# Padding and constant fills divided between the Vector and Pool engines, with their semaphores and waits, in a fused attention plus FFN kernel

A Trainium2 kernel in raw Bass, reviewed for correctness before it was run.

## The reference

~~~python
import numpy as np
import jax
import jax.numpy as jnp
def _softmax(x, axis=-1):
    return jax.nn.softmax(x, axis=axis)
def _gelu(x):
    return jax.nn.gelu(x, approximate=True)
def _silu(x):
    return jax.nn.silu(x)
def _sigmoid(x):
    return jax.nn.sigmoid(x)
def _layernorm(x, axis=-1, eps=1e-05):
    m = jnp.mean(x, axis=axis, keepdims=True)
    v = jnp.var(x, axis=axis, keepdims=True)
    return (x - m) / jnp.sqrt(v + eps)
def _scatter_add(tgt, idx, src, axis=0):
    return tgt.at[idx].add(src)
def _segment_sum(src, seg, n):
    return jax.ops.segment_sum(src, seg, n)
kernel_name = 'mk_seq_postln_d1_jaxref_r8_6379e1'
def setup_inputs(seed: int=0):
    np.random.seed(seed)
    _w = jnp.asarray
    def _L0_attn_setup():
        import jax, jax.numpy as jnp
        import numpy as np
        B, S, D_MODEL = (4, 256, 128)
        NUM_HEADS, HEAD_DIM = (16, 64)
        EPS = 1e-06
        key = jax.random.key(seed)
        ks = jax.random.split(key, 6)
        hd = NUM_HEADS * HEAD_DIM
        scale_in = 1.0 / np.sqrt(D_MODEL)
        scale_hd = 1.0 / np.sqrt(hd)
        return {'x': jax.random.normal(ks[0], (B, S, D_MODEL), dtype=jnp.float32), 'w_q': jax.random.normal(ks[1], (D_MODEL, hd), dtype=jnp.float32) * scale_in, 'w_k': jax.random.normal(ks[2], (D_MODEL, hd), dtype=jnp.float32) * scale_in, 'w_v': jax.random.normal(ks[3], (D_MODEL, hd), dtype=jnp.float32) * scale_in, 'w_proj': jax.random.normal(ks[4], (hd, D_MODEL), dtype=jnp.float32) * scale_hd, 'b_proj': jax.random.normal(ks[5], (D_MODEL,), dtype=jnp.float32) * 0.01, 'ln_gamma': jnp.ones((D_MODEL,), dtype=jnp.float32), 'ln_beta': jnp.zeros((D_MODEL,), dtype=jnp.float32)}
    _L0_attn_in = _L0_attn_setup()
    def _L0_ffn_setup():
        import jax, jax.numpy as jnp
        import numpy as np
        DIM = 128
        HIDDEN = 384
        SCALE = 1.0 / 127.0
        def _dequant(w_int, dtype):
            return w_int.astype(dtype) * jnp.asarray(SCALE, dtype)
        key = jax.random.key(seed)
        k_x, k_g, k_u, k_d = jax.random.split(key, 4)
        x = jax.random.normal(k_x, (4, 256, DIM), dtype=jnp.float32)
        w_gate = jax.random.randint(k_g, (HIDDEN, DIM), -127, 128, dtype=jnp.int32)
        w_up = jax.random.randint(k_u, (HIDDEN, DIM), -127, 128, dtype=jnp.int32)
        w_down = jax.random.randint(k_d, (DIM, HIDDEN), -127, 128, dtype=jnp.int32)
        return {'x': x, 'w_gate': w_gate, 'w_up': w_up, 'w_down': w_down}
    _L0_ffn_in = _L0_ffn_setup()
    _d = {'L0_attn_x': _L0_attn_in['x'], 'L0_attn_w_q': _L0_attn_in['w_q'], 'L0_attn_w_k': _L0_attn_in['w_k'], 'L0_attn_w_v': _L0_attn_in['w_v'], 'L0_attn_w_proj': _L0_attn_in['w_proj'], 'L0_attn_b_proj': _L0_attn_in['b_proj'], 'L0_attn_ln_gamma': _L0_attn_in['ln_gamma'], 'L0_attn_ln_beta': _L0_attn_in['ln_beta'], 'L0_ffn_w_gate': _L0_ffn_in['w_gate'], 'L0_ffn_w_up': _L0_ffn_in['w_up'], 'L0_ffn_w_down': _L0_ffn_in['w_down']}
    _x0 = _d['L0_attn_x']
    _d['L0_attn_x'] = jax.random.normal(jax.random.fold_in(jax.random.key(seed), 1), (4, 1024, 128), dtype=_x0.dtype)
    del _x0
    return _d
def reference(L0_attn_x, L0_attn_w_q, L0_attn_w_k, L0_attn_w_v, L0_attn_w_proj, L0_attn_b_proj, L0_attn_ln_gamma, L0_attn_ln_beta, L0_ffn_w_gate, L0_ffn_w_up, L0_ffn_w_down):
    def _L0_attn_ref(x, w_q, w_k, w_v, w_proj, b_proj, ln_gamma, ln_beta):
        import jax, jax.numpy as jnp
        import numpy as np
        B, S, D_MODEL = (4, 256, 128)
        NUM_HEADS, HEAD_DIM = (16, 64)
        EPS = 1e-06
        def split_heads(t):
            b, s, _ = t.shape
            return t.reshape(b, s, NUM_HEADS, HEAD_DIM).transpose(0, 2, 1, 3)
        q = split_heads(x @ w_q)
        k = split_heads(x @ w_k)
        v = split_heads(x @ w_v)
        scale = HEAD_DIM ** (-0.5)
        attn = jnp.einsum('bnqd,bnkd->bnqk', q, k) * scale
        attn = jax.nn.softmax(attn, axis=-1)
        o = jnp.einsum('bnqk,bnkd->bnqd', attn, v)
        o = o.transpose(0, 2, 1, 3).reshape(x.shape[0], x.shape[1], NUM_HEADS * HEAD_DIM)
        y = o @ w_proj + b_proj + x
        mean = jnp.mean(y, axis=-1, keepdims=True)
        var = jnp.var(y, axis=-1, keepdims=True)
        y = (y - mean) * jax.lax.rsqrt(var + EPS) * ln_gamma + ln_beta
        return y
    def _L0_ffn_ref(x, w_gate, w_up, w_down):
        import jax, jax.numpy as jnp
        import numpy as np
        DIM = 128
        HIDDEN = 384
        SCALE = 1.0 / 127.0
        def _dequant(w_int, dtype):
            return w_int.astype(dtype) * jnp.asarray(SCALE, dtype)
        wg = _dequant(w_gate, x.dtype)
        wu = _dequant(w_up, x.dtype)
        wd = _dequant(w_down, x.dtype)
        gate = jnp.einsum('bsd,hd->bsh', x, wg)
        up = jnp.einsum('bsd,hd->bsh', x, wu)
        h = jax.nn.silu(gate) * up
        return jnp.einsum('bsh,dh->bsd', h, wd)
    x = L0_attn_x
    x = _layernorm(x + _L0_attn_ref(x, L0_attn_w_q, L0_attn_w_k, L0_attn_w_v, L0_attn_w_proj, L0_attn_b_proj, L0_attn_ln_gamma, L0_attn_ln_beta), axis=-1)
    x = _layernorm(x + _L0_ffn_ref(x, L0_ffn_w_gate, L0_ffn_w_up, L0_ffn_w_down), axis=-1)
    return x
_drawn_inputs = setup_inputs
def setup_inputs(seed=0):
    import zlib
    import numpy as np
    out = dict(_drawn_inputs(seed))
    spreads = {'L0_attn_ln_gamma': (1.0, 0.2), 'L0_attn_ln_beta': (0.0, 0.1)}
    factors = {'L0_attn_b_proj': 6.191}
    for name, (base, spread) in spreads.items():
        noise = np.random.default_rng([zlib.crc32(name.encode()), seed]).standard_normal(out[name].shape)
        drawn = base * np.exp(spread * noise) if base else spread * noise
        out[name] = jnp.asarray(drawn.astype(out[name].dtype))
    for name, factor in factors.items():
        out[name] = (out[name] * factor).astype(out[name].dtype)
    return out
~~~

## The kernel before

This version failed with a data race:

~~~text
RaceCondition: Serialization hazard (Pool instruction with Q7 core 4 writing SBUF partitions 64-79 then Pool instruction with Q7 core 0 writing SBUF partitions 64-79): the earlier instruction is Pool instruction #9 and engine Pool is only synchronized with Pool instructions through #8 when the current instruction issues; two Q7 cores both reading, or both writing, the same 16 SBUF partitions at the same time can corrupt data and hang the Pool engine (seen on trn2 hardware). Make the Pool engine wait for the earlier instruction's completion before it issues the current one.
Earlier instruction:
I-303 :  PL TensorScalarAffineSelect out=[dt.float16@neg_ident_set:[[128, 128], [1, 128]]] in=[R[Pool_val_-1082130432_304], dt.float16@neg_ident_set:[[128, 128], [1, 128]]] base=0 pattern=[[-1, 128]] channel_multiplier=1 compare_op=AluOpType.not_equal fill_value=nan  update:S[made]++1
Current instruction:
I-306 :  PL Memset out=[dt.float16@k_h100_set+65536:[[1024, 64], [1, 1024]]] mode=Const constant=15360  update:S[padded]++1
~~~

~~~python
from contextlib import ExitStack
import concourse.bass as bass
from concourse import mybir
F32 = mybir.dt.float32
F16 = mybir.dt.float16
I32 = mybir.dt.int32
ALU = mybir.AluOpType
ACT = mybir.ActivationFunctionType
AX_X = mybir.AxisListType.X
ROWS = (slice(0, 64), slice(64, 128))
def attention_ffn_program(nc, x, w_q, w_k, w_v, w_proj, b_proj, ln_gamma, ln_beta, w_gate, w_up, w_down, out):
    B, S, D = x.shape
    HD = w_q.shape[1]
    HIDDEN = w_gate.shape[0]
    DH = 64
    T = B * S
    TILES = T // 128
    KT = S // 128
    PB = HD // 128
    PAIRS = B * PB
    HB = HIDDEN // 128
    GROUP = 512
    GT = GROUP // 128
    GROUPS = T // GROUP
    RING = 4
    W_SCALE = 64.0
    Q_SCALE = DH ** -0.5 / W_SCALE
    MAXJ = 2 * KT * 2
    assert D == 128 and S == 1024 and DH * 2 == 128 and PB == 8
    with ExitStack() as ctx:
        def sb(name, shape, dt):
            return ctx.enter_context(nc.sbuf_tensor(name, shape, dt))
        def sem(name):
            return ctx.enter_context(nc.semaphore(name))
        x_tok = sb("x_tok", [128, T], F32)
        y_tok = sb("y_tok", [128, T], F32)
        x_split = sb("x_split", [128, B, 2, S], F16)
        w_split = sb("w_split", [128, PB, 6, 128], F16)
        wp_all = sb("wp_all", [128, PB, D], F32)
        x_slot = sb("x_slot", [128, 2, S], F16)
        w_slot = [sb(f"w_slot{s}", [128, 6, 128], F16) for s in range(2)]
        wp_slot = [sb(f"wp_slot{s}", [128, D], F32) for s in range(2)]
        q_hh = [[sb(f"q_hh{s}{h}", [128, S], F16) for h in range(2)] for s in range(2)]
        q_lm = [[sb(f"q_lm{s}{h}", [128, S], F16) for h in range(2)] for s in range(2)]
        k_hl = [[sb(f"k_hl{s}{h}", [128, S], F16) for h in range(2)] for s in range(2)]
        k_h1 = [[sb(f"k_h1{s}{h}", [128, S], F16) for h in range(2)] for s in range(2)]
        v_slot = [sb(f"v_slot{s}", [128, KT, 128], F32) for s in range(2)]
        probs = sb("probs", [128, RING, 2, S], F32)
        prob_sum = [sb(f"prob_sum{s}", [128, 2, S], F32) for s in range(2)]
        o_raw = sb("o_raw", [128, S], F32)
        o_norm = sb("o_norm", [128, S], F32)
        row_sum = sb("row_sum", [128, S], F32)
        row_inv = sb("row_inv", [128, S], F32)
        tile_max = sb("tile_max", [128, MAXJ // 2, 2], F32)
        max16 = sb("max16", [128, MAXJ // 2], F16)
        max_rows = sb("max_rows", [MAXJ // 2, 128], F16)
        ident = sb("ident", [128, 128], F32)
        neg_ident = sb("neg_ident", [128, 128], F16)
        ones64 = sb("ones64", [128, 64], F32)
        b_all = sb("b_all", [128, D], F32)
        gamma_all = sb("gamma_all", [128, D], F32)
        beta_all = sb("beta_all", [128, D], F32)
        wg_t = sb("wg_t", [128, HB, 128], F32)
        wu_t = sb("wu_t", [128, HB, 128], F32)
        wd_t = sb("wd_t", [128, HB, 128], F32)
        stage = probs[:, :, :, :].rearrange("p r h n -> p (r h n)")
        w_stage = [stage[:, k * HD:(k + 1) * HD] for k in range(3)]
        ffn_int = [stage[:, 3 * HD + k * HIDDEN:3 * HD + (k + 1) * HIDDEN].bitcast(I32) for k in range(3)]
        ffn_f = [stage[:, 3 * HD + (3 + k) * HIDDEN:3 * HD + (4 + k) * HIDDEN] for k in range(3)]
        x1_buf = [stage[:, s * GROUP:(s + 1) * GROUP] for s in range(2)]
        x1_t = [stage[:, (2 + s) * GROUP:(3 + s) * GROUP] for s in range(2)]
        sil = stage[:, 4 * GROUP:(4 + HB) * GROUP]
        h_buf = stage[:, (4 + HB) * GROUP:(4 + 2 * HB) * GROUP]
        t_buf, r1_buf, r2_buf, out_buf = ([m[:, s * GROUP:(s + 1) * GROUP] for s in range(2)]
                                          for m in (o_raw, o_norm, row_sum, row_inv))
        parts = [[sb(f"parts{k}{s}", [128, GT, 6], F32) for s in range(2)] for k in range(3)]
        mean_var = [[sb(f"mean_var{k}{s}", [128, GT, 2], F32) for s in range(2)] for k in range(3)]
        rstd = [[sb(f"rstd{k}{s}", [128, GT], F32) for s in range(2)] for k in range(3)]
        minus_half = sb("minus_half", [128, GT], F32)
        EPS = (1e-6, 1e-5, 1e-5)
        eps_tile = [sb(f"eps_tile{k}", [128, GT], F32) for k in range(3)]
        ps = ctx.enter_context(nc.psum_tensor("ps", [128, 4096], F32))
        score_ps = [ps[:, h * S:(h + 1) * S] for h in range(2)]
        o_ps = ps[:, 2048:3072]
        side = ps[:, 3072:4096]
        side_bank = [ps[:, 3072:3584], ps[:, 3584:4096]]
        gate_ps = ps[:, 0:HB * GROUP]
        up_ps = ps[:, HB * GROUP:2 * HB * GROUP]
        turn_ps, down_ps = side_bank
        x_loaded = [sem(f"x_loaded{b}") for b in range(B)]
        qkv_loaded = sem("qkv_loaded")
        ffn_loaded = sem("ffn_loaded")
        vec_loaded = sem("vec_loaded")
        wp_loaded = sem("wp_loaded")
        made = sem("made")
        padded = sem("padded")
        x_turned = sem("x_turned")
        x_high = sem("x_high")
        x_low = sem("x_low")
        w_high = sem("w_high")
        w_low = sem("w_low")
        y_begun = sem("y_begun")
        ffn_cast = sem("ffn_cast")
        ffn_turned = sem("ffn_turned")
        ffn_kept = sem("ffn_kept")
        w_here = [sem(f"w_here{s}") for s in range(2)]
        wp_here = [sem(f"wp_here{s}") for s in range(2)]
        x_here = sem("x_here")
        m_here = [sem(f"m_here{s}") for s in range(2)]
        q_proj = sem("q_proj")
        k_proj = sem("k_proj")
        v_proj = sem("v_proj")
        q_high = sem("q_high")
        k_high = sem("k_high")
        q_low = sem("q_low")
        k_low = sem("k_low")
        q_twin = sem("q_twin")
        k_twin = sem("k_twin")
        v_kept = sem("v_kept")
        max_scores = sem("max_scores")
        row_max = sem("row_max")
        m_joined = sem("m_joined")
        m_turned = sem("m_turned")
        m_rows = sem("m_rows")
        scores = sem("scores")
        exped = sem("exped")
        weighed = sem("weighed")
        summed = sem("summed")
        o_kept = sem("o_kept")
        sum_spread = sem("sum_spread")
        sum_kept = sem("sum_kept")
        inverted = sem("inverted")
        o_normed = sem("o_normed")
        projected = sem("projected")
        y_added = sem("y_added")
        norm_parts = [sem(f"norm_parts{k}") for k in range(3)]
        parts_seen = sem("parts_seen")
        norm_stats = [sem(f"norm_stats{k}") for k in range(3)]
        eps_added = [sem(f"eps_added{k}") for k in range(3)]
        rstd_done = [sem(f"rstd_done{k}") for k in range(3)]
        t_ready = sem("t_ready")
        gamma_done = sem("gamma_done")
        r1_ready = sem("r1_ready")
        x1_ready = sem("x1_ready")
        x1_turned = sem("x1_turned")
        x1_t_kept = sem("x1_t_kept")
        gated = sem("gated")
        silu_done = sem("silu_done")
        h_ready = sem("h_ready")
        downed = sem("downed")
        r2_ready = sem("r2_ready")
        out_ready = sem("out_ready")
        stored = [sem(f"stored{s}") for s in range(2)]
        NSUM = 2 * (KT - 1)
        LAST = PAIRS - 1
        MAX_TILES = (1, 1, 1, 1, 2)
        PROJECT_O_AT = (5, 4)
        O_TILES = 22
        block = ctx.enter_context(nc.Block())
        class Pair:
            def __init__(self, eng, i, off):
                self.eng, self.i, self.off, self.kept = eng, i, off, {}
            def times(self, n, more=0):
                if isinstance(self.i, int):
                    return (2 * self.i + self.off) * n + more
                if n not in self.kept:
                    self.kept[n] = self.eng.snap(self.i * (2 * n))
                return self.kept[n] + (self.off * n + more)
            def second(self, n, more=0):
                if isinstance(self.i, int):
                    return (2 * self.i + self.off) // 2 * n + more
                key = ("half", n)
                if key not in self.kept:
                    self.kept[key] = self.eng.snap(self.i * n)
                return self.kept[key] + (self.off // 2 * n + more)
            def batch(self, n, more=0):
                if isinstance(self.i, int):
                    return (2 * self.i + self.off) // PB * n + more
                return self.eng.snap((self.i + self.off // 2) // (PB // 2) * n + more)
            def step(self, by):
                other = Pair(self.eng, self.i, self.off + by)
                other.kept = self.kept
                return other
            def batch_cols(self):
                if isinstance(self.i, int):
                    b = (2 * self.i + self.off) // PB
                    return slice(b * S, (b + 1) * S)
                assert self.off in (0, 1)
                return bass.ds(self.eng.snap(self.i // (PB // 2) * S), S)
            def cols(self):
                if isinstance(self.i, int):
                    g = 2 * self.i + self.off
                    return slice(g * GROUP, (g + 1) * GROUP)
                return bass.ds(self.times(GROUP), GROUP)
            @property
            def early(self):
                return isinstance(self.i, int) and 2 * self.i + self.off < 2
            @property
            def parity(self):
                return self.off % 2
        def over_pairs(eng, pair):
            pair(Pair(eng, 0, 0), True, False)
            with eng.Fori(0, (PAIRS - 2) // 2) as i:
                kept = {}
                for off in (1, 2):
                    this = Pair(eng, i, off)
                    this.kept = kept
                    pair(this, False, False)
            pair(Pair(eng, LAST // 2, LAST % 2), False, True)
        def over_groups(eng, first_norm, second_norm, third_norm):
            def step(i, off, ahead):
                kept = {}
                for work, by in ((first_norm, 2), (second_norm, 1), (third_norm, 0)):
                    if work and by <= ahead:
                        g = Pair(eng, i, off + by)
                        g.kept = kept
                        work(g)
            if first_norm:
                first_norm(Pair(eng, 0, 0))
                first_norm(Pair(eng, 0, 1))
            if second_norm:
                second_norm(Pair(eng, 0, 0))
            step(0, 0, 2)
            step(0, 1, 2)
            with eng.Fori(1, GROUPS // 2 - 1) as i:
                step(i, 0, 2)
                step(i, 1, 2)
            step(GROUPS // 2 - 1, 0, 1)
            step(GROUPS // 2 - 1, 1, 0)
        first_row = [64, 0]
        x_t = x.rearrange("b (t p) d -> b p t d", p=128)
        out_g = out.rearrange("b (c t p) d -> (b c) p t d", p=128, t=GT)
        @block.sync
        def _(sp):
            for b in range(B):
                sp.dma_start(x_tok[:, b * S:(b + 1) * S].rearrange("p (t d) -> p t d", d=D), x_t[b])\
                  .then_inc(x_loaded[b], 16)
            sp.wait_ge(w_high, 3)
            sp.wait_ge(w_low, 3)
            sp.dma_start(w_slot[0][:, :, :], w_split[:, 0, :, :]).then_inc(w_here[0], 16)
            sp.wait_ge(x_high, 1)
            sp.wait_ge(x_low, 1)
            sp.dma_start(x_slot[:, :, :], x_split[:, 0, :, :]).then_inc(x_here, 16)
            sp.wait_ge(wp_loaded, 16)
            sp.wait_ge(x_high, B)
            sp.wait_ge(x_low, B)
            def batch(b, first, last):
                n0 = b * PB if isinstance(b, int) else sp.snap(b * PB)
                for j in range(PB):
                    s = j % 2
                    if not (last and j == PB - 1):
                        if not (first and j == 0):
                            sp.wait_ge(v_proj, n0 + j)
                        sp.dma_start(w_slot[1 - s][:, :, :], w_split[:, (j + 1) % PB, :, :])\
                          .then_inc(w_here[1 - s], 16)
                    if not (first and j < 2):
                        sp.wait_ge(projected, n0 + (j - 1))
                    sp.dma_start(wp_slot[s][:, :], wp_all[:, j, :]).then_inc(wp_here[s], 16)
                    if j == PB - 1 and not last:
                        sp.wait_ge(v_proj, n0 + PB)
                        sp.dma_start(x_slot[:, :, :], x_split[:, bass.ds(b + 1, 1), :, :]
                                     .rearrange("p a l n -> p (a l) n")).then_inc(x_here, 16)
                    sp.wait_ge(m_rows, n0 + (j + 1))
                    for h in range(2):
                        row = first_row[h]
                        sp.dma_start(q_lm[s][h][row:row + 1, :].rearrange("a (t n) -> a t n", n=128),
                                     max_rows[KT * h:KT * (h + 1), :])\
                          .then_inc(m_here[s], 16)
            batch(0, True, False)
            with sp.Fori(1, B - 1) as b:
                batch(b, False, False)
            batch(B - 1, False, True)
            with sp.Fori(0, GROUPS // 2) as i:
                for s in range(2):
                    sp.wait_ge(out_ready, i * 2 + (s + 1))
                    sp.dma_start(out_g[bass.ds(i * 2 + s, 1), :, :, :].rearrange("a p t d -> p (a t) d"),
                                 out_buf[s].rearrange("p (t d) -> p t d", d=D)).then_inc(stored[s], 16)
            for s in range(2):
                sp.wait_ge(stored[s], 16 * (GROUPS // 2))
        @block.gpsimd
        def _(pool):
            for k, m in enumerate((ident, neg_ident)):
                pool.memset(m[:, :], 0.0).then_inc(made, 1)
                pool.wait_ge(made, 2 * k + 1)
                pool.affine_select(out=m[:, :], in_=m[:, :], compare_op=ALU.not_equal, fill=-1.0 if k else 1.0,
                                   base=0, pattern=[[-1, 128]], channel_multiplier=1).then_inc(made, 1)
            for s in range(2):
                for h in range(2):
                    other = ROWS[1 - h]
                    pool.memset(k_h1[s][h][other, :], 1.0).then_inc(padded, 1)
                    pool.memset(q_lm[s][h][other, :], 0.0).then_inc(padded, 1)
            pool.memset(ones64[:, :], 1.0).then_inc(padded, 1)
            pool.memset(minus_half[:, :], -0.5).then_inc(padded, 1)
            for k in range(3):
                pool.memset(eps_tile[k][:, :], EPS[k]).then_inc(padded, 1)
            pool.wait_ge(vec_loaded, 48)
            for b in range(B):
                cols = slice(b * S, (b + 1) * S)
                tiles = x_tok[:, cols].rearrange("p (t d) -> p t d", d=D)
                over = [128, KT, D]
                pool.wait_ge(x_loaded[b], 16)
                pool.tensor_tensor(y_tok[:, cols].rearrange("p (t d) -> p t d", d=D), tiles,
                                   b_all[:, :].unsqueeze(1).to_broadcast(over), ALU.add).then_inc(y_begun, 1)
                pool.wait_ge(x_turned, b + 1)
                pool.wait_ge(y_begun, 2 * b + 1)
                pool.tensor_tensor(tiles, tiles, beta_all[:, :].unsqueeze(1).to_broadcast(over), ALU.add)\
                    .then_inc(y_begun, 1)
            def pair(p, first, last):
                tot = prob_sum[p.parity]
                for kt in range(1, KT):
                    for h in range(2):
                        pool.wait_ge(exped, p.times(2 * KT, 2 * kt + h + 1))
                        if kt == 1 and not first:
                            pool.wait_ge(sum_spread, p.times(1, -1))
                        if kt == 1:
                            a = probs[:, 0, h, :]
                        else:
                            pool.wait_ge(summed, p.times(NSUM, 2 * (kt - 2) + h + 1))
                            a = tot[:, h, :]
                        pool.tensor_tensor(tot[:, h, :], a, probs[:, kt % RING, h, :], ALU.add).then_inc(summed, 1)
            over_pairs(pool, pair)
            def rstd_of(g, k, joined, done):
                s = g.parity
                pool.wait_ge(joined, g.times(1, 1))
                pool.tensor_tensor(rstd[k][s][:, :], mean_var[k][s][:, :, 1], eps_tile[k][:, :], ALU.add)\
                    .then_inc(eps_added[k], 1)
                pool.wait_ge(eps_added[k], g.times(1, 1))
                pool.tensor_tensor(rstd[k][s][:, :], rstd[k][s][:, :], minus_half[:, :], ALU.pow).then_inc(done, 1)
            def first_norm(g):
                rstd_of(g, 0, norm_stats[0], rstd_done[0])
                s = g.parity
                pool.wait_ge(t_ready, g.times(1, 1))
                tiles = t_buf[s].rearrange("p (t d) -> p t d", d=D)
                pool.tensor_tensor(tiles, tiles, gamma_all[:, :].unsqueeze(1).to_broadcast([128, GT, D]), ALU.mult)\
                    .then_inc(gamma_done, 1)
                pool.wait_ge(gamma_done, g.times(1, 1))
                pool.tensor_tensor(r1_buf[s], t_buf[s], x_tok[:, g.cols()], ALU.add).then_inc(r1_ready, 1)
            def second_norm(g):
                rstd_of(g, 1, norm_stats[1], rstd_done[1])
            def third_norm(g):
                rstd_of(g, 2, norm_stats[2], rstd_done[2])
            over_groups(pool, first_norm, second_norm, third_norm)
        @block.scalar
        def _(act):
            for k, w in enumerate((w_q, w_k, w_v)):
                act.dma_start(w_stage[k], w).then_inc(qkv_loaded, 16)
            for vec, all_ in ((b_proj, b_all), (ln_gamma, gamma_all), (ln_beta, beta_all)):
                act.dma_start(all_[:, :], vec.rearrange("(a n) -> a n", a=1).to_broadcast([128, D]))\
                   .then_inc(vec_loaded, 16)
            act.dma_start(wp_all[:, :, :], w_proj.rearrange("(j p) d -> p j d", p=128)).then_inc(wp_loaded, 16)
            for k, w in enumerate((w_gate, w_up)):
                act.dma_start(ffn_int[k].rearrange("p (j d) -> p j d", d=D), w.rearrange("(j p) d -> p j d", p=128))\
                   .then_inc(ffn_loaded, 16)
            act.dma_start(ffn_int[2], w_down).then_inc(ffn_loaded, 16)
            act.wait_ge(qkv_loaded, 48)
            for k in range(3):
                act.activation(w_split[:, :, 2 * k, :], w_stage[k].rearrange("p (j n) -> p j n", n=128),
                               ACT.Copy, scale=W_SCALE).then_inc(w_high, 1)
            for b in range(B):
                act.wait_ge(x_turned, b + 1)
                act.activation(x_split[:, b, 0, :], ps[:, b * S:(b + 1) * S], ACT.Copy).then_inc(x_high, 1)
            for k, w_t in enumerate((wg_t, wu_t, wd_t)):
                act.wait_ge(ffn_turned, k + 1)
                act.activation(w_t[:, :, :], ps[:, k * 512:k * 512 + HIDDEN].rearrange("p (j n) -> p j n", n=128),
                               ACT.Copy).then_inc(ffn_kept, 1)
            def keep_q(n):
                act.wait_ge(q_proj, n.times(1, 1))
                for h in range(2):
                    act.activation(q_hh[n.parity][h][ROWS[h], :], side[ROWS[h], :], ACT.Copy, scale=Q_SCALE)\
                       .then_inc(q_high, 1)
            def keep_k(n):
                act.wait_ge(k_proj, n.times(1, 1))
                for h in range(2):
                    act.activation(k_h1[n.parity][h][ROWS[h], :], side[ROWS[h], :], ACT.Copy, scale=1 / W_SCALE)\
                       .then_inc(k_high, 1)
            def keep_v(n):
                act.wait_ge(v_proj, n.times(1, 1))
                act.activation(v_slot[n.parity][:, :, :], side.rearrange("p (t n) -> p t n", n=128), ACT.Copy,
                               scale=1 / W_SCALE).then_inc(v_kept, 1)
            def keep_max_rows(n, first=False):
                act.wait_ge(m_turned, n.times(1, 1))
                if not first:
                    before = n.step(-1)
                    act.wait_ge(m_here[before.parity], before.second(32, 32))
                act.activation(max_rows[:, :], side[0:MAXJ // 2, 0:128], ACT.Copy).then_inc(m_rows, 1)
            def exp(p, kt, h, first):
                j = 2 * kt + h
                act.wait_ge(scores, p.times(2 * KT, j + 1))
                if kt >= RING:
                    act.wait_ge(weighed, p.times(KT, kt - RING + 1))
                    act.wait_ge(summed, p.times(NSUM, 2 * max(kt - RING - 1, 0) + h + 1))
                elif not first:
                    act.wait_ge(weighed, p.times(KT, kt - RING + 1))
                    act.wait_ge(summed, p.times(NSUM, 2 * (kt - RING - 1) + h + 1))
                act.activation(probs[:, kt % RING, h, :], score_ps[h], ACT.Exp).then_inc(exped, 1)
            def keep_o(q, first):
                act.wait_ge(weighed, q.times(KT, KT))
                if not first:
                    act.wait_ge(o_normed, q.times(1))
                act.activation(o_raw[:, :], o_ps, ACT.Copy).then_inc(o_kept, 1)
            def keep_sum(q, first):
                act.wait_ge(sum_spread, q.times(1, 1))
                if not first:
                    act.wait_ge(inverted, q.times(KT))
                act.activation(row_sum[:, :], side, ACT.Copy).then_inc(sum_kept, 1)
            start = Pair(act, 0, 0)
            keep_q(start)
            keep_k(start)
            keep_v(start)
            keep_max_rows(start, True)
            def pair(p, first, last, second=False):
                n, q = p.step(1), p.step(-1)
                for kt in range(KT):
                    exp(p, kt, 0, first)
                    if kt == 0 and not last:
                        keep_q(n)
                    if kt == 1 and not last:
                        keep_v(n)
                    if kt == KT - 1 and not last:
                        keep_max_rows(n)
                    exp(p, kt, 1, first)
                    if kt == 0:
                        if not first:
                            keep_o(q, False)
                        if not last:
                            keep_k(n)
                    if kt == 1 and not first:
                        keep_sum(q, False)
            over_pairs(act, pair)
            end = Pair(act, LAST // 2, LAST % 2)
            keep_o(end, False)
            keep_sum(end, False)
            def turn_kept(g):
                act.wait_ge(x1_turned, g.times(1, 1))
                act.activation(x1_t[g.parity], turn_ps, ACT.Copy).then_inc(x1_t_kept, 1)
            def silu(g):
                act.wait_ge(gated, g.times(1, 1))
                act.wait_ge(h_ready, g.times(1))
                act.activation(sil, gate_ps, ACT.Silu).then_inc(silu_done, 1)
            over_groups(act, None, turn_kept, silu)
        @block.tensor
        def _(pe):
            pe.wait_ge(made, 4)
            for b in range(B):
                pe.wait_ge(x_loaded[b], 16)
                for t in range(b * KT, (b + 1) * KT):
                    mm = pe.transpose(ps[:, t * 128:(t + 1) * 128], x_tok[:, t * D:(t + 1) * D], ident[:, :])
                mm.then_inc(x_turned, 1)
            pe.wait_ge(x_high, B)
            pe.wait_ge(x_low, B)
            pe.wait_ge(ffn_cast, 3)
            for k in range(3):
                for j in range(HB):
                    mm = pe.transpose(ps[:, k * 512 + j * 128:k * 512 + (j + 1) * 128],
                                      ffn_f[k][:, j * 128:(j + 1) * 128], ident[:, :])
                mm.then_inc(ffn_turned, 1)
            def project(n, k, done):
                w = w_slot[n.parity]
                for t, (wp, xp) in enumerate(((2 * k, 1), (2 * k + 1, 0), (2 * k, 0))):
                    for c in range(2):
                        mm = pe.matmul(side_bank[c], w[:, wp, :], x_slot[:, xp, c * 512:(c + 1) * 512],
                                       start=t == 0, stop=t == 2)
                mm.then_inc(done, 1)
            def project_q(n, first=False):
                pe.wait_ge(w_here[n.parity], n.second(16, 16))
                pe.wait_ge(x_here, n.batch(16, 16))
                if not first:
                    pe.wait_ge(m_rows, n.times(1))
                project(n, 0, q_proj)
            def project_k(n):
                pe.wait_ge(q_high, n.times(2, 2))
                pe.wait_ge(q_low, n.times(2, 2))
                project(n, 1, k_proj)
            def project_v(n):
                pe.wait_ge(k_high, n.times(2, 2))
                pe.wait_ge(k_low, n.times(2, 2))
                w = w_slot[n.parity]
                for t in range(KT):
                    for i, (wp, xp) in enumerate(((4, 1), (5, 0), (4, 0))):
                        mm = pe.matmul(side[:, t * 128:(t + 1) * 128], x_slot[:, xp, t * 128:(t + 1) * 128],
                                       w[:, wp, :], start=i == 0, stop=i == 2)
                mm.then_inc(v_proj, 1)
            def max_tiles(n, a, b):
                for c in range(a, b):
                    h, qt, half = c // (2 * KT), c // 2 % KT, c % 2
                    if c == 0:
                        pe.wait_ge(q_twin, n.times(2, 2))
                        pe.wait_ge(k_twin, n.times(2, 2))
                    if c >= 2:
                        pe.wait_ge(row_max, n.times(MAXJ, c - 1))
                    pe.matmul(side_bank[c % 2], q_hh[n.parity][h][:, qt * 128:(qt + 1) * 128],
                              k_hl[n.parity][h][:, half * 512:(half + 1) * 512], start=True, stop=True)\
                      .then_inc(max_scores, 1)
            def turn_max(n):
                pe.wait_ge(m_joined, n.times(1, 1))
                pe.matmul(side[0:MAXJ // 2, 0:128], max16[:, :], neg_ident[:, :], start=True, stop=True)\
                  .then_inc(m_turned, 1)
            def score_high(p, kt, h, first):
                j = 2 * kt + h
                if not (first and j < 2):
                    pe.wait_ge(exped, p.times(2 * KT, j - 1))
                s, keys = p.parity, slice(kt * 128, (kt + 1) * 128)
                for c in range(2):
                    pe.matmul(score_ps[h][:, c * 512:(c + 1) * 512], k_hl[s][h][:, keys],
                              q_hh[s][h][:, c * 512:(c + 1) * 512], start=True, stop=False)
            def score_low(p, kt, h):
                s, keys = p.parity, slice(kt * 128, (kt + 1) * 128)
                if kt == 0 and h == 0:
                    pe.wait_ge(m_here[s], p.second(32, 32))
                for c in range(2):
                    mm = pe.matmul(score_ps[h][:, c * 512:(c + 1) * 512], k_h1[s][h][:, keys],
                                   q_lm[s][h][:, c * 512:(c + 1) * 512], start=False, stop=True)
                mm.then_inc(scores, 1)
            def weigh(p, kt, first):
                pe.wait_ge(exped, p.times(2 * KT, 2 * kt + 2))
                if kt == 0:
                    pe.wait_ge(v_kept, p.times(1, 1))
                    if not first:
                        pe.wait_ge(o_kept, p.times(1))
                for c in range(2):
                    for h in range(2):
                        mm = pe.matmul(o_ps[ROWS[h], c * 512:(c + 1) * 512], v_slot[p.parity][:, kt, ROWS[h]],
                                       probs[:, kt % RING, h, c * 512:(c + 1) * 512],
                                       start=kt == 0, stop=kt == KT - 1)
                mm.then_inc(weighed, 1)
            def spread_sum(q, last):
                if not last:
                    pe.wait_ge(v_kept, q.times(1, 3))
                pe.wait_ge(summed, q.times(NSUM, NSUM))
                for c in range(2):
                    for h in range(2):
                        mm = pe.matmul(side[ROWS[h], c * 512:(c + 1) * 512], ones64[:, :],
                                       prob_sum[q.parity][:, h, c * 512:(c + 1) * 512], start=True, stop=True)
                mm.then_inc(sum_spread, 1)
            def project_o(q):
                pe.wait_ge(o_normed, q.times(1, 1))
                pe.wait_ge(wp_here[q.parity], q.second(16, 16))
                for t in range(KT):
                    mm = pe.matmul(side[:, t * D:(t + 1) * D], o_norm[:, t * 128:(t + 1) * 128],
                                   wp_slot[q.parity][:, :], start=True, stop=True)
                mm.then_inc(projected, 1)
            start = Pair(pe, 0, 0)
            pe.wait_ge(ffn_kept, 3)
            project_q(start, True)
            project_k(start)
            project_v(start)
            pe.wait_ge(v_kept, 1)
            max_tiles(start, 0, MAXJ)
            turn_max(start)
            pe.wait_ge(padded, 10)
            pe.wait_ge(q_low, 2)
            def pair(p, first, last):
                n, q = p.step(1), p.step(-1)
                c = 0
                for kt in range(KT):
                    score_high(p, kt, 0, first)
                    for point in range(5):
                        if point == 1:
                            score_low(p, kt, 0)
                        if point == 2:
                            score_high(p, kt, 1, first)
                        if point == 3:
                            score_low(p, kt, 1)
                        if point == 4:
                            if kt:
                                weigh(p, kt - 1, first)
                            elif not first:
                                weigh(q, KT - 1, False)
                        if kt == 0 and not last:
                            if point == 1:
                                project_q(n)
                            if point == 4:
                                project_k(n)
                        if kt == 1:
                            if point == 1 and not last:
                                project_v(n)
                            if point == 4 and not first:
                                spread_sum(q, last)
                        if (kt, point) == PROJECT_O_AT and not first:
                            if not last:
                                pe.wait_ge(row_max, n.times(MAXJ, c))
                            project_o(q)
                        if kt >= 2 and not last:
                            more = min(MAX_TILES[point], MAXJ - c)
                            if more:
                                if c == 0:
                                    if first:
                                        pe.wait_ge(v_kept, n.times(1, 1))
                                    else:
                                        pe.wait_ge(sum_kept, q.times(1, 1))
                                if not first and (kt, point) == PROJECT_O_AT:
                                    pe.wait_ge(y_added, q.times(1, 1))
                                max_tiles(n, c, c + more)
                                c += more
                        if kt == KT - 1 and point == 2 and not last:
                            turn_max(n)
            over_pairs(pe, pair)
            end = Pair(pe, LAST // 2, LAST % 2)
            weigh(end, KT - 1, False)
            pe.wait_ge(y_added, LAST)
            spread_sum(end, True)
            pe.wait_ge(sum_kept, LAST + 1)
            project_o(end)
            def turn(g):
                pe.wait_ge(x1_ready, g.times(1, 1))
                for t in range(GT):
                    mm = pe.transpose(turn_ps[:, t * 128:(t + 1) * 128], x1_buf[g.parity][:, t * D:(t + 1) * D],
                                      ident[:, :])
                mm.then_inc(x1_turned, 1)
            def gate_up(g):
                pe.wait_ge(x1_t_kept, g.times(1, 1))
                pe.wait_ge(h_ready, g.times(1))
                for w_t, dst in ((wg_t, gate_ps), (wu_t, up_ps)):
                    for j in range(HB):
                        mm = pe.matmul(dst[:, j * GROUP:(j + 1) * GROUP], w_t[:, j, :], x1_t[g.parity],
                                       start=True, stop=True)
                mm.then_inc(gated, 1)
            def down(g):
                pe.wait_ge(h_ready, g.times(1, 1))
                pe.wait_ge(r2_ready, g.times(1))
                for t in range(GT):
                    for j in range(HB):
                        mm = pe.matmul(down_ps[:, t * D:(t + 1) * D],
                                       h_buf[:, j * GROUP + t * 128:j * GROUP + (t + 1) * 128], wd_t[:, j, :],
                                       start=j == 0, stop=j == HB - 1)
                mm.then_inc(downed, 1)
            def second_norm(g):
                turn(g)
            def third_norm(g):
                gate_up(g)
                down(g)
            pe.wait_ge(y_added, PAIRS)
            over_groups(pe, None, second_norm, third_norm)
        @block.vector
        def _(dve):
            dve.wait_ge(qkv_loaded, 48)
            for k in range(3):
                dve.wait_ge(w_high, k + 1)
                dve.scalar_tensor_tensor(out=w_split[:, :, 2 * k + 1, :],
                                         in0=w_stage[k].rearrange("p (j n) -> p j n", n=128), scalar=W_SCALE,
                                         in1=w_split[:, :, 2 * k, :], op0=ALU.mult, op1=ALU.subtract)\
                   .then_inc(w_low, 1)
            for b in range(B):
                dve.wait_ge(x_high, b + 1)
                dve.tensor_tensor(x_split[:, b, 1, :], ps[:, b * S:(b + 1) * S], x_split[:, b, 0, :], ALU.subtract)\
                   .then_inc(x_low, 1)
            dve.wait_ge(ffn_loaded, 48)
            for k in range(3):
                dve.tensor_scalar(ffn_f[k], ffn_int[k], 1.0 / 127.0, None, ALU.mult).then_inc(ffn_cast, 1)
            def part_q(n):
                s = n.parity
                dve.wait_ge(q_proj, n.times(1, 1))
                for h in range(2):
                    dve.wait_ge(q_high, n.times(2, h + 1))
                    dve.scalar_tensor_tensor(out=q_lm[s][h][ROWS[h], :], in0=side[ROWS[h], :], scalar=Q_SCALE,
                                             in1=q_hh[s][h][ROWS[h], :], op0=ALU.mult, op1=ALU.subtract)\
                       .then_inc(q_low, 1)
                for h in range(2):
                    dve.tensor_copy(q_hh[s][h][ROWS[1 - h], :], q_hh[s][h][ROWS[h], :]).then_inc(q_twin, 1)
            def part_k(n):
                s = n.parity
                dve.wait_ge(k_proj, n.times(1, 1))
                for h in range(2):
                    dve.wait_ge(k_high, n.times(2, h + 1))
                    dve.scalar_tensor_tensor(out=k_hl[s][h][ROWS[1 - h], :], in0=side[ROWS[h], :],
                                             scalar=1 / W_SCALE, in1=k_h1[s][h][ROWS[h], :], op0=ALU.mult,
                                             op1=ALU.subtract).then_inc(k_low, 1)
                for h in range(2):
                    dve.tensor_copy(k_hl[s][h][ROWS[h], :], k_h1[s][h][ROWS[h], :]).then_inc(k_twin, 1)
            def max_tile(n, c):
                dve.wait_ge(max_scores, n.times(MAXJ, c + 1))
                dve.tensor_reduce(tile_max[:, c // 2, c % 2:c % 2 + 1], side_bank[c % 2], AX_X, ALU.max)\
                   .then_inc(row_max, 1)
            def join_max(n, first=False):
                dve.wait_ge(row_max, n.times(MAXJ, MAXJ))
                if not first:
                    dve.wait_ge(m_turned, n.times(1))
                dve.tensor_tensor(max16[:, :], tile_max[:, :, 0], tile_max[:, :, 1], ALU.max).then_inc(m_joined, 1)
            def invert(q, part):
                dve.wait_ge(sum_kept, q.times(1, 1))
                cols = slice(part * (S // KT), (part + 1) * (S // KT))
                dve.reciprocal(row_inv[:, cols], row_sum[:, cols]).then_inc(inverted, 1)
            def norm_o(q, first):
                dve.wait_ge(inverted, q.times(KT, KT))
                dve.wait_ge(o_kept, q.times(1, 1))
                if not first:
                    dve.wait_ge(projected, q.times(1))
                dve.tensor_tensor(o_norm[:, :], o_raw[:, :], row_inv[:, :], ALU.mult).then_inc(o_normed, 1)
            def add_y(q, first):
                dve.wait_ge(projected, q.times(1, 1))
                y = y_tok[:, q.batch_cols()]
                dve.tensor_tensor(y, side, y, ALU.add).then_inc(y_added, 1)
            start = Pair(dve, 0, 0)
            part_q(start)
            part_k(start)
            for c in range(MAXJ):
                max_tile(start, c)
            join_max(start, True)
            dve.wait_ge(y_begun, 2 * B)
            def pair(p, first, last):
                n, q = p.step(1), p.step(-1)
                if not last:
                    part_q(n)
                    part_k(n)
                for c in range(MAXJ):
                    if not last:
                        max_tile(n, c)
                    if not first:
                        if c % 2 and c < 2 * KT:
                            invert(q, c // 2)
                        if c == 2 * KT - 1:
                            norm_o(q, False)
                        if c == O_TILES - 1:
                            add_y(q, False)
                if not last:
                    join_max(n)
            over_pairs(dve, pair)
            end = Pair(dve, LAST // 2, LAST % 2)
            for part in range(KT):
                invert(end, part)
            norm_o(end, False)
            add_y(end, False)
            dve.wait_ge(y_added, PAIRS)
            def stats_of(g, k, tiles):
                s = g.parity
                for t in range(GT):
                    dve.bn_stats(parts[k][s][:, t, :], tiles[:, t, :]).then_inc(norm_parts[k], 1)
                for t in range(GT):
                    if t == 0:
                        dve.wait_ge(norm_parts[k], g.times(GT, GT))
                        dve.sem_inc(parts_seen, 1)
                    last = dve.bn_aggr(mean_var[k][s][:, t, :], parts[k][s][:, t, :])
                last.then_inc(norm_stats[k], 1)
            def apply(g, k, dst, tiles, done):
                s = g.parity
                dve.wait_ge(rstd_done[k], g.times(1, 1))
                for t in range(GT):
                    last = dve.tensor_scalar(dst[:, t * D:(t + 1) * D], tiles[:, t, :], mean_var[k][s][:, t, 0:1],
                                             rstd[k][s][:, t:t + 1], ALU.subtract, ALU.mult)
                last.then_inc(done, 1)
            def split_tiles(a):
                return a.rearrange("p (t d) -> p t d", d=D)
            def first_norm(g):
                y = split_tiles(y_tok[:, g.cols()])
                stats_of(g, 0, y)
                apply(g, 0, t_buf[g.parity], y, t_ready)
            def second_norm(g):
                dve.wait_ge(r1_ready, g.times(1, 1))
                r1 = split_tiles(r1_buf[g.parity])
                stats_of(g, 1, r1)
                apply(g, 1, x1_buf[g.parity], r1, x1_ready)
            def third_norm(g):
                s = g.parity
                dve.wait_ge(silu_done, g.times(1, 1))
                dve.wait_ge(downed, g.times(1))
                dve.tensor_tensor(h_buf, up_ps, sil, ALU.mult).then_inc(h_ready, 1)
                dve.wait_ge(downed, g.times(1, 1))
                dve.tensor_tensor(r2_buf[s], down_ps, x1_buf[s], ALU.add).then_inc(r2_ready, 1)
                dve.wait_ge(r2_ready, g.times(1, 1))
                r2 = split_tiles(r2_buf[s])
                stats_of(g, 2, r2)
                if not g.early:
                    dve.wait_ge(stored[s], g.second(16))
                apply(g, 2, out_buf[s], r2, out_ready)
            over_groups(dve, first_norm, second_norm, third_norm)
_INS = ['L0_attn_x', 'L0_attn_w_q', 'L0_attn_w_k', 'L0_attn_w_v', 'L0_attn_w_proj', 'L0_attn_b_proj',
        'L0_attn_ln_gamma', 'L0_attn_ln_beta', 'L0_ffn_w_gate', 'L0_ffn_w_up', 'L0_ffn_w_down']
_OUTS = [((4, 1024, 128), 'float32')]
def kernel(**inputs):
    import numpy as _np
    import concourse.bacc as _bacc
    from concourse import mybir as _mybir
    from concourse.bass_utils import run_bass_kernel_spmd as _run
    nc = _bacc.Bacc("TRN2", target_bir_lowering=False, num_devices=1)
    arrays, args = {}, []
    for name in _INS:
        a = _np.ascontiguousarray(inputs[name])
        arrays[f"in_{name}_dram"] = a
        args.append(nc.dram_tensor(f"in_{name}_dram", a.shape, _mybir.dt.from_np(a.dtype), kind="ExternalInput").ap())
    for i, (shape, dtype) in enumerate(_OUTS):
        dt = _mybir.dt.from_np(_np.dtype(dtype))
        args.append(nc.dram_tensor(f"out_{i}_dram", shape, dt, kind="ExternalOutput").ap())
    attention_ffn_program(nc, *args)
    r = _run(nc, [arrays], core_ids=[0])
    return r.results[0]["out_0_dram"]
~~~

## The change

The half-height fills of `k_h1` (ones) and `q_lm` (zeros) move from the Pool engine to the head of the Vector program. Every remaining Pool instruction then spans all 128 partitions, and each Q7 core stays on its own sixteen. The full-height constants get their own semaphore `consts`, while `padded` now counts the eight Vector fills. PE waits for both semaphores, Pool waits for its constants before the norms, and SP waits for the fills before its DMA lays the negated row maxima over one padding row.

~~~diff
--- before.py
+++ after.py
@@ -92,8 +92,9 @@
         ffn_loaded = sem("ffn_loaded")
         vec_loaded = sem("vec_loaded")
         wp_loaded = sem("wp_loaded")
         made = sem("made")
+        consts = sem("consts")
         padded = sem("padded")
         x_turned = sem("x_turned")
         x_high = sem("x_high")
         x_low = sem("x_low")
@@ -260,8 +261,10 @@
                         sp.wait_ge(v_proj, n0 + PB)
                         sp.dma_start(x_slot[:, :, :], x_split[:, bass.ds(b + 1, 1), :, :]
                                      .rearrange("p a l n -> p (a l) n")).then_inc(x_here, 16)
                     sp.wait_ge(m_rows, n0 + (j + 1))
+                    if first and j < 2:
+                        sp.wait_ge(padded, 8)
                     for h in range(2):
                         row = first_row[h]
                         sp.dma_start(q_lm[s][h][row:row + 1, :].rearrange("a (t n) -> a t n", n=128),
                                      max_rows[KT * h:KT * (h + 1), :])\
@@ -283,17 +286,12 @@
                 pool.memset(m[:, :], 0.0).then_inc(made, 1)
                 pool.wait_ge(made, 2 * k + 1)
                 pool.affine_select(out=m[:, :], in_=m[:, :], compare_op=ALU.not_equal, fill=-1.0 if k else 1.0,
                                    base=0, pattern=[[-1, 128]], channel_multiplier=1).then_inc(made, 1)
-            for s in range(2):
-                for h in range(2):
-                    other = ROWS[1 - h]
-                    pool.memset(k_h1[s][h][other, :], 1.0).then_inc(padded, 1)
-                    pool.memset(q_lm[s][h][other, :], 0.0).then_inc(padded, 1)
-            pool.memset(ones64[:, :], 1.0).then_inc(padded, 1)
-            pool.memset(minus_half[:, :], -0.5).then_inc(padded, 1)
+            pool.memset(ones64[:, :], 1.0).then_inc(consts, 1)
+            pool.memset(minus_half[:, :], -0.5).then_inc(consts, 1)
             for k in range(3):
-                pool.memset(eps_tile[k][:, :], EPS[k]).then_inc(padded, 1)
+                pool.memset(eps_tile[k][:, :], EPS[k]).then_inc(consts, 1)
             pool.wait_ge(vec_loaded, 48)
             for b in range(B):
                 cols = slice(b * S, (b + 1) * S)
                 tiles = x_tok[:, cols].rearrange("p (t d) -> p t d", d=D)
@@ -318,8 +316,9 @@
                             pool.wait_ge(summed, p.times(NSUM, 2 * (kt - 2) + h + 1))
                             a = tot[:, h, :]
                         pool.tensor_tensor(tot[:, h, :], a, probs[:, kt % RING, h, :], ALU.add).then_inc(summed, 1)
             over_pairs(pool, pair)
+            pool.wait_ge(consts, 5)
             def rstd_of(g, k, joined, done):
                 s = g.parity
                 pool.wait_ge(joined, g.times(1, 1))
                 pool.tensor_tensor(rstd[k][s][:, :], mean_var[k][s][:, :, 1], eps_tile[k][:, :], ALU.add)\
@@ -546,9 +545,10 @@
             project_v(start)
             pe.wait_ge(v_kept, 1)
             max_tiles(start, 0, MAXJ)
             turn_max(start)
-            pe.wait_ge(padded, 10)
+            pe.wait_ge(padded, 8)
+            pe.wait_ge(consts, 1)
             pe.wait_ge(q_low, 2)
             def pair(p, first, last):
                 n, q = p.step(1), p.step(-1)
                 c = 0
@@ -632,8 +632,13 @@
             pe.wait_ge(y_added, PAIRS)
             over_groups(pe, None, second_norm, third_norm)
         @block.vector
         def _(dve):
+            for s in range(2):
+                for h in range(2):
+                    other = ROWS[1 - h]
+                    dve.memset(k_h1[s][h][other, :], 1.0).then_inc(padded, 1)
+                    dve.memset(q_lm[s][h][other, :], 0.0).then_inc(padded, 1)
             dve.wait_ge(qkv_loaded, 48)
             for k in range(3):
                 dve.wait_ge(w_high, k + 1)
                 dve.scalar_tensor_tensor(out=w_split[:, :, 2 * k + 1, :],
~~~

## The check

The check is the build for the chip, then a run in the instruction-level simulator with its race detector on. The run must end, and the outputs must be finite and agree with the reference within bounds. The ways it can end:

A. it passes
B. a data race: two accesses to the same memory (SBUF, PSUM or DRAM) that nothing orders, a PSUM bank conflict among them
C. a semaphore race: a wait that different increments can meet, or an increment or clear that is not ordered with a wait and can change what the wait sees
D. deadlock or hang: instructions wait on each other for ever, whether the build finds the cycle, the simulator stops, or the run times out
E. NaN or inf turns up in an output or on the way
F. wrong values: finite, but they differ from the reference by more than the check allows
G. a read of memory that was never written or still holds another tile's data, or an access out of bounds
H. the build refuses the kernel: no space, an operand or instruction that the hardware rules do not allow, or a check of the builder such as low-precision accumulation
I. the chip stops the program with an error

## The review, before the run

**The change itself**

- Pool: the remaining memsets, `affine_select` and `tensor_tensor` calls all start at partition 0 and span 128 partitions. The reported cross-core overlap is gone.
- `padded`: 2·2·2 = 8 Vector increments, and PE and SP both wait for 8. The fills are the first Vector instructions and wait on nothing, so no cycle arises.
- `consts`: five in-order Pool increments. `ones64` is the first, so PE's wait for 1 is right. Pool waits for 5 before `eps_tile` and `minus_half` are read.
- `q_lm` padding row: the fill and the later DMA write are ordered by `sp.wait_ge(padded, 8)`. ACT and DVE write only `ROWS[h]` of `k_h1` and `q_lm`, which is disjoint from the fills.

The reported failure stopped near the start of the Pool program, so that run says little about the pair loop or the FFN.

**Pair loop, `probs` ring: least trusted**

Pool step (kt, h) leaves `summed` at 14p + 2(kt−1) + h + 1, since `NSUM` = 14 and there is no step 0.

ACT refills slot kt of pair p, last read by step kt+4 of pair p−1. The count needed is 14(p−1) + 2(kt+3) + h + 1 = 14p + 2(kt−4) + h + 1. The code waits for `2 * (kt - RING - 1) + h + 1`, which is one step (two counts) short.

Example: `exp(1, 0, 0)` overwrites `probs[:, 0, 0, :]`. Pool reads that slot at pair 0 step kt=4, h=0, which is count 7. ACT waits for 5. The highest count it has waited for earlier is 6, at `exp(0, 7, 1)`.

No other path covers it:
- PE's only wait on `summed` is in `spread_sum`, at kt=1 point 4 of the next pair. That protects kt=2 and 3 but not kt=0 and 1.
- `weighed` orders only PE's reads.
- DVE and SP wait on nothing from this Pool loop.

The kt ≥ RING branch is right: kt=4 and 5 need step 1, kt=6 step 2, kt=7 step 3.

**FFN prologue, `turn_ps`**

`over_groups` makes PE run `turn(0)` and then `turn(1)` before `gate_up(0)`. `turn(1)` waits only for `x1_ready` ≥ 2, which comes from DVE and Pool. ACT's `turn_kept(0)` reads the same bank, and PE first waits on `x1_t_kept` in `gate_up(0)`, which is later. So PE's write and ACT's read are unordered.

From `turn(2)` on, `down(g-1)` → `h_ready` → `silu_done` covers it, because ACT runs `turn_kept(g)` before `silu(g-1)`.

Both gaps may be harmless in simulated time. A detector that follows waits reports them all the same.

**Checked and found safe**

- `prob_sum`: `sum_spread` ≥ p−1 covers pair p−2.
- Side banks 6 and 7 in the pair loop: `q_high`/`q_low`, `k_high`/`k_low`, `v_kept`, `sum_kept`, `row_max`, `m_joined`, `y_added` and `m_rows` cover the reuses.
- ACT and DVE reading `side` together use different 64-row halves, hence different quadrants.
- `w_slot`, `x_slot`, `wp_slot`: the `v_proj` and `projected` thresholds match the two-deep rotation of `w_slot` and `wp_slot` and the reload of the single `x_slot` once per batch. `x_here` batch arithmetic is right.
- `max_rows` and `m_here`: 32 per pair, waited for before reuse.
- `o_ps`, `o_raw`, `row_sum`, `o_norm`: covered by `o_kept`, `o_normed`, `inverted` and `projected`.
- PSUM start flags: by the Trainium skill's "PSUM — Partial Sum Buffer", a start clears a bank × quadrant. Score groups have their own banks, and the two weigh halves lie in different quadrants.
- Staging in `probs`: consumed before the first exp, through `ffn_kept` and the projections.
- Deadlock: kt = 0, 1 and 7 were traced on PE, ACT and DVE, and no cycle was found.
- Capacity: about 185 KiB per partition and 80 semaphores. The earlier version already built.
- Numerics: hi/lo fp16 splits keep about 22 bits, and the fp16 shift by the maximum cancels in softmax.

A 4%, B 87%, C 3%, D 2%, E 1%, F 1%, G 1%, H 1%, I 0%.

Forecast: B.

## The result

The version failed with a data race.

~~~text
RaceCondition: Single-core race (core 0)
WRITE(probs) without proper synchronization with prior op READ(probs) which is Pool instruction #29, but this WRITE is only synchronized with Pool instructions through #28.
Prior Instruction I-352 :  PL TensorTensor wait:S[summed]>=5 out=[dt.float32@prob_sum0_set:[[2048, 128], [1, 1024]]] in=[dt.float32@prob_sum0_set:[[2048, 128], [1, 1024]], dt.float32@probs_set:[[8192, 128], [1, 1024]]] op=AluOpType.add  update:S[summed]++1
Current Instruction I-866 : ACT Activation wait:S[summed]>=R[Activation_tmp_863] out=[dt.float32@probs_set:[[8192, 128], [1, 1024]]] in=[dt.float32@ps_set:[[4096, 128], [1, 1024]], 0, 1, 0] func=ActivationFunctionType.Exp  update:S[exped]++1
~~~

## The repair

A later version passed the same check. Against the failing version:

~~~diff
--- before.py
+++ after.py
@@ -390,7 +390,7 @@
                     act.wait_ge(summed, p.times(NSUM, 2 * max(kt - RING - 1, 0) + h + 1))
                 elif not first:
                     act.wait_ge(weighed, p.times(KT, kt - RING + 1))
-                    act.wait_ge(summed, p.times(NSUM, 2 * (kt - RING - 1) + h + 1))
+                    act.wait_ge(summed, p.times(NSUM, 2 * (kt - RING) + h + 1))
                 act.activation(probs[:, kt % RING, h, :], score_ps[h], ACT.Exp).then_inc(exped, 1)
             def keep_o(q, first):
                 act.wait_ge(weighed, q.times(KT, KT))
@@ -525,6 +525,8 @@
             def spread_sum(q, last):
                 if not last:
                     pe.wait_ge(v_kept, q.times(1, 3))
+                else:
+                    pe.wait_ge(m_rows, PAIRS)
                 pe.wait_ge(summed, q.times(NSUM, NSUM))
                 for c in range(2):
                     for h in range(2):
@@ -603,6 +605,7 @@
             project_o(end)
             def turn(g):
                 pe.wait_ge(x1_ready, g.times(1, 1))
+                pe.wait_ge(x1_t_kept, g.times(1))
                 for t in range(GT):
                     mm = pe.transpose(turn_ps[:, t * 128:(t + 1) * 128], x1_buf[g.parity][:, t * D:(t + 1) * D],
                                       ident[:, :])
~~~

## Which parts matter

Each of these was run through the same check:

- only the part of the repair at lines 393 to 393 (from `act.wait_ge(summed, p.times(NSUM, 2 * (kt - RING - 1) + h + 1))`) of the failing version: failed with a data race ("PsumBankConflict: PSUM bank conflict (core 0): PE WRITE(ps) and the earlier Activation READ(ps) both use PSUM bank 6, partitions 0-31, and nothing orders them: the earlier instruction is Activation instruction #789 and engine PE is only synchronized with Activation instructions through #788. Two engines may not access one 2048-byte PSUM bank within the same 32-partition quadrant at the same time, reads included and whether or not their bytes overlap (here partitions 0-127 on Activation and 0-127 on PE): the bank is one single-ported RAM per partition and")
- only the part of the repair at lines 528 to 528 (from `pe.wait_ge(summed, q.times(NSUM, NSUM))`) of the failing version: failed with a data race, as before
- only the part of the repair at lines 606 to 606 (from `for t in range(GT):`) of the failing version: failed with a data race, as before
- the repair without its part at lines 393 to 393 (from `act.wait_ge(summed, p.times(NSUM, 2 * (kt - RING - 1) + h + 1))`) of the failing version: failed with a data race, as before
- the repair without its part at lines 528 to 528 (from `pe.wait_ge(summed, q.times(NSUM, NSUM))`) of the failing version: passed the check
- the repair without its part at lines 606 to 606 (from `for t in range(GT):`) of the failing version: failed with a data race ("PsumBankConflict: PSUM bank conflict (core 0): PE WRITE(ps) and the earlier Activation READ(ps) both use PSUM bank 6, partitions 0-31, and nothing orders them: the earlier instruction is Activation instruction #789 and engine PE is only synchronized with Activation instructions through #788. Two engines may not access one 2048-byte PSUM bank within the same 32-partition quadrant at the same time, reads included and whether or not their bytes overlap (here partitions 0-127 on Activation and 0-127 on PE): the bank is one single-ported RAM per partition and")

## Why

**The fault**

ACT refills the ring `probs` in `exp`. For kt below `RING`, in every pair after the first, the wait is `act.wait_ge(summed, p.times(NSUM, 2 * (kt - RING - 1) + h + 1))`. It is one Pool step, or two counts, too low.

`NSUM` is 2·7 = 14, because Pool starts at step 1: `for kt in range(1, KT)`. After step (kt, h) of pair p the count is 14p + 2(kt−1) + h + 1. Slot kt of pair p was last read by step kt+4 of pair p−1. The count needed is therefore 14(p−1) + 2(kt+3) + h + 1 = 14p + 2(kt−4) + h + 1. The code asks for 14p + 2(kt−5) + h + 1.

**How the message comes about**

The Pool instruction carries `wait:S[summed]>=5` and writes `prob_sum0`. That immediate value is pair 0, kt = 4, h = 0, since 2·(4−2)+0+1 = 5. It reads slot 0 and raises the count to 7.

ACT's `exp(1, 0, 0)` writes the same bytes and waits for 14 − 10 + 1 = 5. The highest count ACT has waited for by then is 6, in `exp(0, 7, 1)`.

The numbers fit. The earlier message numbers the second `affine_select` Pool instruction #9. Counting one number per data instruction, the five constant fills are #10–14 and the eight adds #15–22. Pair 0's steps 1 to 3 are then #23–28, and step 4, h = 0 is #29. Count 6 is #28, so ACT is one instruction short.

The change under review does not touch this line. It is the same in the version before, whose run stopped at an earlier hazard in the Pool program.

**The repair**

- Line 393, with `2 * (kt - RING)`, gives exactly the count derived above: 7 for `exp(1, 0, 0)`. It is a real ordering wait, so it cures the race. The repair without it fails as before.
- The wait on `x1_t_kept` in `turn` cures a second, independent race. `over_groups` makes PE run `turn(0)` and `turn(1)` before `gate_up(0)`, where PE first waits on `x1_t_kept`. So `turn(1)` could write `turn_ps`, which is bank 6, while ACT's `turn_kept(0)` read it. With only line 393 repaired, the check reports a PE write against an Activation read on bank 6. PE was synchronized up to one ACT instruction earlier. That fits the code: ACT's last instruction before `turn_kept(0)` is `keep_sum(end)`, and PE waits for it through `sum_kept`. For g = 1 the new wait asks for 1.
- The wait on `m_rows` in `spread_sum` is not needed, for the repair without it passed. In the last pair PE has already passed `pe.wait_ge(m_here[s], p.second(32, 32))` in `score_low` at kt = 0. SP issues that DMA only after waiting on `m_rows`, so `keep_max_rows` is already ordered before `spread_sum`.

Lines 393 and 606 are each necessary, and together they are enough.

**Not settled**

The bank message does not name the two source lines, so `turn(1)` and `turn_kept(0)` are read from the code and the repair. No run shows whether values would have come out wrong.

## On a chip

Yes, possibly: for ring slots 0 and 1 nothing holds ACT's new exponentials back until Pool has read the old ones, so a late Pool would sum the wrong pair's values into the softmax denominator. The Trainium skill's "Trainium Architecture — The Big Picture" calls unsynchronised access to the same memory by independent engines a real hazard; whether the timing is ever bad enough is not shown. The second race is worse by "PSUM — Partial Sum Buffer" of the Trainium skill: a TensorE write meeting a ScalarE read in one bank and quadrant raises an error (status 1004), and the reader mostly gets wrong data.

## The review in hindsight

The forecast was right, and so was the cause.

The step that decided it was to derive the needed `summed` count from Pool's own loop. The review noted that there is no step 0, wrote the count after each step, and compared the result with the `kt - RING - 1` wait. It named the very pair of instructions reported, Pool's pair 0 step 4 and ACT's `exp(1, 0, 0)`. It also gave 7 needed, 5 asked and 6 known, which match instruction #29 and "through #28".

It then looked for another path and showed why `spread_sum` covers slots 2 and 3 but not 0 and 1. It separately checked the kt ≥ `RING` branch, which the repair left alone.

Its second suspicion, `turn(1)` against `turn_kept(0)` on `turn_ps`, fits the bank 6 conflict reported by the run with only line 393 repaired, and the wait added in `turn` removes that conflict. Its finding that reuse of the side banks in the pair loop was already covered agrees with the run that passed without the extra `m_rows` wait, though the review did not spell out the path through `m_here`.

No real flaw affects the result.

## What to carry to other kernels

When a ring slot is refilled across an outer trip, derive the wait for each consumer from that consumer's own count. A consumer that starts its loop at 1 has fewer increments than the producer has tiles, and an offset that is right inside a trip must be worked out again at the seam. Check the prologue of a software pipeline separately: the steady loop may order a single-buffered PSUM bank through a later stage that the first two trips have not yet reached. When a run stopped at an early hazard, treat the code after that point as unchecked.
